# A change to a kernel

A Trainium2 kernel in raw Bass. Each change is traced through the code before it is run; then its result is given, and at the end why.

## The inputs

The reference program's inputs, by name, type and shape:

~~~text
L0_attn_x: float32 [4, 512, 128]
L0_attn_ln_g: float32 [128]
L0_attn_ln_b: float32 [128]
L0_attn_sq_w: float32 [128, 128]
L0_attn_sq_b: float32 [128]
L0_attn_srw_w: float32 [128, 128]
L0_attn_srw_b: float32 [128]
L0_attn_res_scale: float32 [1]
L0_attn_in_proj_w: float32 [128, 512]
L0_attn_conv_w: float32 [256, 4]
L0_attn_conv_b: float32 [256]
L0_attn_x_proj_w: float32 [256, 40]
L0_attn_dt_w: float32 [8, 256]
L0_attn_dt_b: float32 [256]
L0_attn_A_log: float32 [256, 16]
L0_attn_D: float32 [256]
L0_attn_out_proj_w: float32 [256, 128]
L0_ffn_w_gate: float32 [352, 128]
L0_ffn_w_up: float32 [352, 128]
L0_ffn_w_down: float32 [128, 352]
~~~

## The kernel

This version passes the check below. Parts that the changes do not touch are left out, as marked.

~~~python
import concourse.bass as bass
from concourse import mybir
from contextlib import ExitStack
def mamba_fp4_sandwich_kernel(nc, x_d, columns, sq_w, srw_w, in_proj_w, conv_w, x_proj_w, dt_w, out_proj_w,
                              w_gate, w_up, w_down, out_d):
    fp32 = mybir.dt.float32
    i32 = mybir.dt.int32
    ALU = mybir.AluOpType
    ACT = mybir.ActivationFunctionType
    AX = mybir.AxisListType
    B, L, DM = x_d.shape
    P = 128
    DI = in_proj_w.shape[1] // 2
    DT = DI // P
    NS = (columns.shape[1] - 5 - 3 * DT) // DT
    TAPS = conv_w.shape[1]
    R = dt_w.shape[0]
    NX = R + 2 * NS
    C = L // P
    F = w_gate.shape[0]
    FT = [(i, min(P, F - i)) for i in range(0, F, P)]
    NF = len(FT)
    BLK = 16
    LB = DM // BLK * C
    HB = F // BLK * C
    WW = 2 * NF * DM + F
    WB = WW // BLK
    EPS = 1e-5
    MAGIC = float(2 ** 22)
    FLOOR = 1.5 * MAGIC
    NUDGE = 1.0 + 2.0 ** -22
    HALF = NS * DT
    TURN, WEIGH, GATHER = 3, 4, 5
    HR = 4
    PLACE = dict(
        mom1=-34, rs1=-32, norm1=-31, rs2=-28, norm2=-27, taps=-27, hnT=-26, h1T=-25, sq=-24, hT=-23,
        conv0=-22, ug0=-18, conv1=-18, ug1=-14, u=-13, xp=-12, dtB=-11, cp=-7, Ct=-6, dp0=-10, xb0=-9,
        dp1=-9, xb1=-8, ax=-7, ex=-6, dd=-5, lg=-5, lc=-4, delta=-2, du=-1, z0=0, zg0=1, z1=2, zg1=3, zs=4,
        y_read=37, yg=38, op=40, y2T=41, sr=42, y3T=43, y3t=44, mom3=45, rs3=48, norm3=49, x1=50, mom4=51,
        rs4=53, norm4=54, hx=55, hfM=57, hfq=58, hfqd=59, hfqT=60, hfT=61,
        g0=62, th0=63, gd0=64, up0=63, ud0=65, g1=64, th1=65, gd1=66, up1=65, ud1=67, hx2_0=68, hM_0=70, hq_0=71,
        hqd_0=73, g2=66, th2=67, gd2=68, up2=67, ud2=69, g3=68, th3=69, gd3=70, up3=69, ud3=71,
        hx2_1=72, hM_1=74, hq_1=75, hqd_1=77,
        hqT0=78, hqTe0=79, hqT1=79, hqTe1=80, hqT2=80, hqTe2=81, down=82, mom5=84, rs5=86, norm5=87, o=88,
        w_scale=-21, w_magic=-19, w_round=-17, w_mult=-15, wT=-4, wTe=-3)
    FIRST = min(PLACE.values())
    LAST = HALF * (B - 1) + max(PLACE.values()) + 1
    READ_BY = dict(hnT="h1T", sq="hT", conv0="ug0", conv1="ug1", xp="dtB", cp="Ct", dp0="xb0", dp1="xb1", z0="zg0",
# ... lines 49 to 51 left out
    Y, DECAY, TURNED, SIDE = (0, 1), (2, 3), (4, 7), (5, 6)
    ALL = SIDE + Y + TURNED + DECAY
    def side_banks():
        until, place = {n: FIRST - 1 for n in ALL}, {}
        uses = [(HALF * b + PLACE[p], HALF * b + PLACE[r], p, b) for p, r in READ_BY.items() for b in range(B)]
        uses += [(PLACE["wT"], PLACE["wTe"], f"w{i}", 0) for i in range(3)]
        for start, end, p, b in sorted(uses):
            whole = (end < 0) or (b == B - 1 and PLACE.get(p, 0) >= PLACE["op"])
            n = min(ALL if whole else SIDE, key=lambda n: until[n])
            place[p, b], until[n] = n, end
        return place
    def due(h, piece):
        b, off = divmod(h - PLACE[piece], HALF)
        return [b] if off == 0 and 0 <= b < B else []
    ctx = ExitStack()
    with ctx:
        def sb(name, shape, dt=fp32):
            return ctx.enter_context(nc.sbuf_tensor(name, shape, dt))
        def sem(name):
            return ctx.enter_context(nc.semaphore(name))
        bank = [ctx.enter_context(nc.psum_tensor(f"bank{i}", [P, 512], fp32)) for i in range(8)]
# ... lines 73 to 89 left out
        ident = sb("ident", [P, P])
        minus_half = sb("minus_half", [P, C])
# ... lines 92 to 95 left out
        zs = sb("zs", [P, 2, DT, L])
        delta = sb("delta", [P, 2, DT, L])
        du = sb("du", [P, 2, DT, L])
        Ct = sb("Ct", [P, B, C, NS])
        dtBC = sb("dtBC", [NX, L])
        stats = sb("stats", [P, C, 6])
        mv = sb("mv", [P, B, C, 2])
        ve = sb("ve", [P, B, C])
        rstd = sb("rstd", [P, B, C])
        BR = 4
        Bbc = sb("Bbc", [P, 2, BR, L])
        scratch = nc.dram_tensor("b_rows", (B, NS, L), fp32, kind="Internal").ap()
        th = sb("th", [P, DT, L])
        half = sb("half", [P, DT, L])
        xb = sb("xb", [P, DT, L])
        ex = sb("ex", [P, DT, L])
        lg = sb("lg", [P, DT, L])
        dd = sb("dd", [P, DT, L])
        h1T = sb("h1T", [P, L])
        hT = sb("hT", [P, L])
# ... lines 116 to 121 left out
        hft = sb("hft", [P, L])
# ... lines 123 to 126 left out
        ht = sb("ht", [P, C * F])
        hqT = sb("hqT", [P, NF, L])
        wM, wt = hM[:, 0:WW], ht[:, 0:WW]
        amax = sb("amax", [P, max(HB, WB)])
        recip = sb("recip", [P, max(HB, WB)])
        nsc_hf = sb("nsc_hf", [P, LB])
        nsc_hh = sb("nsc_hh", [P, HB])
        nsc_w = sb("nsc_w", [P, WB])
# ... lines 135 to 137 left out
        names = ("cols_in sqw_in in_w_in par_in w_in out_done const_ready link_v link_g tap_ready a_ready "
                 "mv1 rs1 mv2 rs2 hn_ready hnT_ready h1T_ready sq_ready hT_ready conv_ready ug_ready u_ready "
                 "z_ready zg_ready zs_ready xp_ready dtB_ready cp_ready C_ready dp_ready xb_ready ax_ready "
                 "ex_ready lg_ready dd_ready lc_ready delta_ready du_ready "
                 "dA_ready dB_ready scan_done hT2_ready hc_ready hc_used y_read "
# ... lines 143 to 146 left out
        S = {n: sem(n) for n in names.split()}
# ... lines 148 to 150 left out
        turned = [bank[n] for n in TURNED]
        bank_of = side_banks()
        def flat(v):
            return v.rearrange("p a b -> p (a b)")
        def halves(v, j):
            return v[:, j * (C * F // 2):(j + 1) * (C * F // 2)]
        steps = range(FIRST, LAST + 1)
        x_v = x_d.rearrange("b (c p) d -> p b c d", p=P)
        out_v = out_d.rearrange("b (c p) d -> p b c d", p=P)
        xs_v = xs[:, :, :].rearrange("p (b c) d -> p b c d", c=C)
        h0_v = h0[:, :, :].rearrange("p (b c) d -> p b c d", c=C)
        hn_v = hn[:, :, :].rearrange("p (b c) d -> p b c d", c=C)
# ... lines 163 to 193 left out
        def _(pool):
            n = [0]
            def link(ins):
                n[0] += 1
                ins.then_inc(S["link_g"], 1)
                pool.wait_ge(S["link_g"], n[0])
# ... lines 200 to 205 left out
            nc.gpsimd.affine_select(out=ident[:, :], in_=ident[:, :], compare_op=ALU.not_equal, fill=1.0, base=0,
                                    pattern=[[-1, P]], channel_multiplier=1).then_inc(S["const_ready"], 1)
            def rsqrt(k, b):
                pool.wait_ge(S[f"mv{k}"], b + 1)
                nc.gpsimd.tensor_tensor(rstd[:, b, :], ve[:, b, :], minus_half[:, :], ALU.pow).then_inc(S[f"rs{k}"], 1)
            def times_blocks(v, neg_scale, blocks):
                vb = v.rearrange("p (k e) -> p k e", e=BLK)
                return nc.gpsimd.tensor_tensor(vb, vb, neg_scale.unsqueeze(2).broadcast_to([P, blocks, BLK]), ALU.mult)
            pool.wait_ge(S["const_ready"], 1)
            for h in steps:
                for b in due(h, "rs1"):
                    rsqrt(1, b)
                for b in due(h, "rs2"):
                    rsqrt(2, b)
                for b in due(h, "lc"):
                    pool.wait_ge(S["dd_ready"], b + 1)
                    pool.wait_ge(S["lg_ready"], b + 1)
                    link(nc.gpsimd.tensor_tensor(dd[:, :], ex[:, :], dd[:, :], ALU.subtract))
                    nc.gpsimd.tensor_tensor(lg[:, :], lg[:, :], dd[:, :], ALU.add).then_inc(S["lc_ready"], 1)
                for b in due(h, "du"):
                    pool.wait_ge(S["delta_ready"], b + 1)
                    if b >= 2:
                        pool.wait_ge(S["dB_ready"], NS * (b - 1))
                    nc.gpsimd.tensor_tensor(du[:, b % 2], delta[:, b % 2], u[:, b % 2],
                                            ALU.mult).then_inc(S["du_ready"], 1)
                if h % DT == 0 and 0 <= h < HALF * B:
# ... lines 232 to 240 left out
                    row = Bbc[:, load % 2, s % BR, :].unsqueeze(1).broadcast_to([P, DT, L])
                    nc.gpsimd.tensor_tensor(dB[:, k % HR], du[:, b % 2], row, ALU.mult).then_inc(S["dB_ready"], 1)
                if h == PLACE["w_mult"]:
                    pool.wait_ge(S["wq_ready"], 1)
                    times_blocks(wt, nsc_w[:, :], WB).then_inc(S["wqd_ready"], 1)
                for b in due(h, "yg"):
                    pool.wait_ge(S["y_read"], b + 1)
                    nc.gpsimd.tensor_tensor(u[:, b % 2], u[:, b % 2], zs[:, b % 2], ALU.mult).then_inc(S["yg_ready"], 1)
                for b in due(h, "rs3"):
                    rsqrt(3, b)
                for b in due(h, "x1"):
                    pool.wait_ge(S["ln3_ready"], b + 1)
                    nc.gpsimd.tensor_tensor(xs_v[:, b], xs_v[:, b], hn_v[:, b], ALU.add).then_inc(S["x1_ready"], 1)
                for b in due(h, "rs4"):
                    rsqrt(4, b)
                for b in due(h, "hfqd"):
                    pool.wait_ge(S["hfq_ready"], b + 1)
                    times_blocks(hft[:, :], nsc_hf[:, :], LB).then_inc(S["hfqd_ready"], 1)
                for j in range(2):
                    for b in due(h, f"hqd_{j}"):
                        pool.wait_ge(S["hq_ready"], 2 * b + j + 1)
                        times_blocks(halves(ht, j), nsc_hh[:, j * HB // 2:(j + 1) * HB // 2],
                                     HB // 2).then_inc(S["hqd_ready"], 1)
                for b in due(h, "rs5"):
                    rsqrt(5, b)
                for b in due(h, "o"):
                    pool.wait_ge(S["ln5_ready"], b + 1)
                    nc.gpsimd.tensor_tensor(hn_v[:, b], xs_v[:, b], hn_v[:, b], ALU.add).then_inc(S["o_ready"], 1)
        @block.scalar
        def _(act):
# ... lines 271 to 276 left out
            def decay(h):
                b, s, dt = h // HALF, h % HALF // DT, h % DT
                if h >= 2:
                    act.wait_ge(S["scan_done"], h - 1)
                nc.scalar.activation(dA_bank[h % 2][:, :], delta[:, b % 2, dt], ACT.Exp,
                                     scale=negA[:, dt, s:s + 1]).then_inc(S["dA_ready"], 1)
            def weigh(v):
                b, s, p = v // HALF, v % HALF // 2, v % 2
                k = v // 2
                act.wait_ge(S["hT2_ready"], v + 1)
                if k >= 2:
                    act.wait_ge(S["hc_used"], k - 1)
                for c in (2 * p, 2 * p + 1):
                    last = nc.scalar.activation(hc[:, k % 2, c], turned[v % 2][:, (c % 2) * DI:(c % 2 + 1) * DI],
                                                ACT.Copy, scale=Ct[:, b, c, s:s + 1])
                last.then_inc(S["hc_ready"], 1)
            for h in steps:
                if 0 <= h - WEIGH < HALF * B:
# ... lines 295 to 310 left out
                for dt in range(DT):
                    for b in due(h, f"ug{dt}"):
# ... lines 313 to 317 left out
                        nc.scalar.activation(half[:, dt], bank[bank_of[f"conv{dt}", b]][:, :], ACT.Identity,
                                             bias=convbh[:, dt:dt + 1], scale=0.5).then_inc(S["ug_ready"], 1)
                    for b in due(h, f"zg{dt}"):
                        act.wait_ge(S["z_ready"], DT * b + dt + 1)
                        act.wait_ge(S["u_ready"], b + 1)
# ... lines 323 to 403 left out
        def _(pe):
            def transposed(out, src, start=True, stop=True):
                m = src.shape[0]
                return nc.tensor.matmul(out, src, ident[0:m, 0:m], start=start, stop=stop, is_transpose=True)
            pe.wait_ge(S["const_ready"], 1)
            freed = {}
            def claim(n):
                if n in freed:
                    pe.wait_ge(*freed[n])
            def turn(v):
                k, p = divmod(v, 2)
                pe.wait_ge(S["scan_done"], DT * (k + 1))
                if v >= 2:
                    pe.wait_ge(S["hc_ready"], v - 1)
                for c in (2 * p, 2 * p + 1):
                    for dt in range(DT):
                        o = (c % 2) * DI + dt * P
                        last = transposed(turned[v % 2][:, o:o + P], hs[:, k % HR, dt, c * P:(c + 1) * P])
                last.then_inc(S["hT2_ready"], 1)
            def gather(v):
                k, p = divmod(v, 2)
                b, s = divmod(k, NS)
                pe.wait_ge(S["hc_ready"], v + 1)
                if s == 0 and p == 0 and b > 0:
                    pe.wait_ge(S["y_read"], b)
                for c in (2 * p, 2 * p + 1):
                    for dt in range(DT):
                        last = transposed(y_bank[dt][:, c * P:(c + 1) * P], hc[:, k % 2, c, dt * P:(dt + 1) * P],
                                          start=(s == 0 and c == 0), stop=(s == NS - 1 and c == C - 1))
                if p == 1:
                    last.then_inc(S["hc_used"], 1)
            for h in steps:
# ... lines 436 to 439 left out
                for b in due(h, "hnT"):
                    pe.wait_ge(S["hn_ready"], b + 1)
# ... lines 442 to 446 left out
                for b in due(h, "sq"):
                    pe.wait_ge(S["sqw_in"], 16)
                    pe.wait_ge(S["h1T_ready"], b + 1)
                    claim(bank_of["sq", b])
                    nc.tensor.matmul(bank[bank_of["sq", b]][:, :], sqw[:, :], h1T[:, :], start=True,
                                     stop=True).then_inc(S["sq_ready"], 1)
                    freed[bank_of["sq", b]] = (S["hT_ready"], b + 1)
                for dt in range(DT):
                    for lag in range(TAPS):
                        for b in due(h - lag, f"conv{dt}"):
                            if lag == 0:
                                pe.wait_ge(S["tap_ready"], 1)
                                pe.wait_ge(S["hT_ready"], b + 1)
                                claim(bank_of[f"conv{dt}", b])
                            last = nc.tensor.matmul(bank[bank_of[f"conv{dt}", b]][:, lag:L], tapw[:, TAPS - 1 - lag, dt * P:(dt + 1) * P],
# ... lines 462 to 465 left out
                for b in due(h, "xp"):
                    pe.wait_ge(S["par_in"], 16 * 4)
                    pe.wait_ge(S["u_ready"], b + 1)
                    claim(bank_of["xp", b])
                    for dt in range(DT):
                        last = nc.tensor.matmul(bank[bank_of["xp", b]][0:NX, :], xpw[:, dt], u[:, b % 2, dt],
# ... lines 472 to 481 left out
                for dt in range(DT):
                    for b in due(h, f"dp{dt}"):
                        pe.wait_ge(S["dtB_ready"], b + 1)
# ... lines 485 to 506 left out
                for b in due(h, "op"):
                    pe.wait_ge(S["yg_ready"], b + 1)
                    claim(bank_of["op", b])
                    for dt in range(DT):
                        last = nc.tensor.matmul(bank[bank_of["op", b]][:, :], outw[:, dt], u[:, b % 2, dt], start=(dt == 0),
                                                stop=(dt == DT - 1))
                    last.then_inc(S["op_ready"], 1)
                    freed[bank_of["op", b]] = (S["y2T_ready"], b + 1)
                for b in due(h, "sr"):
                    pe.wait_ge(S["y2T_ready"], b + 1)
                    claim(bank_of["sr", b])
                    nc.tensor.matmul(bank[bank_of["sr", b]][:, :], srww[:, :], y2T[:, :], start=True,
                                     stop=True).then_inc(S["sr_ready"], 1)
                    freed[bank_of["sr", b]] = (S["y3T_ready"], b + 1)
                for b in due(h, "y3t"):
                    pe.wait_ge(S["y3T_ready"], b + 1)
# ... lines 523 to 527 left out
                for b in due(h, "hfqT"):
                    pe.wait_ge(S["hfqd_ready"], b + 1)
# ... lines 530 to 534 left out
                for c in range(C):
                    for m, (piece, ready, read) in enumerate((("g", "g_ready", "g_read"), ("up", "up_ready", "up_read"))):
                        for b in due(h, f"{piece}{c}"):
                            n = bank_of[f"{piece}{c}", b]
                            pe.wait_ge(S["hfT_ready"], b + 1)
                            if m == 0 and c == 0:
                                pe.wait_ge(S["wT_read"], 2 + NF)
# ... lines 542 to 545 left out
                for i, (f, m) in enumerate(FT):
                    for b in due(h, f"hqT{i}"):
                        n = bank_of[f"hqT{i}", b]
                        pe.wait_ge(S["hqd_ready"], 2 * (b + 1))
                        claim(n)
                        for c in range(C):
# ... lines 552 to 554 left out
                for j in range(2):
                    for b in due(h - j, "down"):
                        if j == 0:
                            pe.wait_ge(S["hqT_read"], NF * (b + 1))
# ... lines 559 to 561 left out
                                last = nc.tensor.matmul(bank[bank_of["down", b]][:, c * P:(c + 1) * P],
                                                        hqT[0:m, i, c * P:(c + 1) * P], wdT[0:m, i, :],
                                                        start=(i == 0), stop=(i == NF - 1))
# ... lines 565 to 568 left out
        def _(dve):
            n = [0]
            def link(ins):
                n[0] += 1
                ins.then_inc(S["link_v"], 1)
                dve.wait_ge(S["link_v"], n[0])
            def moments_a(rows):
                for c in range(C // 2):
                    nc.vector.bn_stats(stats[:, c, :], rows(c))
            def moments_b(k, b, rows):
                for c in range(C // 2, C):
                    last = nc.vector.bn_stats(stats[:, c, :], rows(c))
                link(last)
                for c in range(C):
                    last = nc.vector.bn_aggr(mv[:, b, c, :], stats[:, c, :])
                link(last)
                nc.vector.tensor_scalar(ve[:, b, :], mv[:, b, :, 1], EPS, None, ALU.add).then_inc(S[f"mv{k}"], 1)
            def normed(k, b, rows, out):
                dve.wait_ge(S[f"rs{k}"], b + 1)
                for c in range(C):
                    last = nc.vector.tensor_scalar(out[:, c], rows(c), mv[:, b, c, 0:1], rstd[:, b, c:c + 1],
                                                   ALU.subtract, ALU.mult)
                return last
            def scales(v, blocks, neg_scale, unit):
                am, rc = amax[:, 0:blocks], recip[:, 0:blocks]
                link(nc.vector.tensor_reduce(am, v.rearrange("p (k e) -> p k e", e=BLK), AX.X, ALU.max,
                                             apply_absolute_value=True))
                nc.vector.tensor_scalar(rc, am, NUDGE / 6.0, 1e-12 * unit * NUDGE, ALU.mult, ALU.max)
                link(nc.vector.tensor_scalar(neg_scale, am, -1.0 / (6.0 * unit), -1e-12, ALU.mult, ALU.min))
                link(nc.vector.reciprocal(rc, rc))
            def scaled(v, blocks):
                vb = v.rearrange("p (k e) -> p k e", e=BLK)
                return nc.vector.tensor_tensor(vb, vb, recip[:, 0:blocks].unsqueeze(2).broadcast_to([P, blocks, BLK]),
                                               ALU.mult)
            def lifted(v, magic, t):
                return nc.vector.scalar_tensor_tensor(t, magic, FLOOR, v, ALU.max, ALU.add)
            def lowered(magic, t):
                return nc.vector.scalar_tensor_tensor(t, magic, FLOOR, t, ALU.max, ALU.subtract)
            for h in steps:
                for b in due(h, "y_read"):
# ... lines 609 to 612 left out
                    last.then_inc(S["y_read"], 1)
# ... lines 614 to 636 left out
                for b in due(h, "norm1"):
                    link(normed(1, b, lambda c: xs_v[:, b, c], h0_v[:, b]))
                for b in due(h - 1, "norm1"):
                    moments_a(lambda c: h0_v[:, b, c])
                for b in due(h - 2, "norm1"):
                    moments_b(2, b, lambda c: h0_v[:, b, c])
                for b in due(h, "norm2"):
                    normed(2, b, lambda c: h0_v[:, b, c], hn_v[:, b]).then_inc(S["hn_ready"], 1)
                for b in due(h, "hT"):
                    dve.wait_ge(S["sq_ready"], b + 1)
                    if b >= 1:
                        dve.wait_ge(S["z_ready"], DT * b)
                    nc.vector.scalar_tensor_tensor(hT[:, :], bank[bank_of["sq", b]][:, :], sqb[:, 0:1], h1T[:, :],
                                                   ALU.add, ALU.add).then_inc(S["hT_ready"], 1)
                for b in due(h, "u"):
                    dve.wait_ge(S["ug_ready"], DT * (b + 1))
                    if b >= 2:
                        dve.wait_ge(S["op_ready"], b - 1)
                    nc.vector.scalar_tensor_tensor(flat(u[:, b % 2]), flat(th[:, :, :]), 1.0, flat(half[:, :, :]),
                                                   ALU.add, ALU.mult).then_inc(S["u_ready"], 1)
                for b in due(h, "zs"):
                    dve.wait_ge(S["zg_ready"], DT * (b + 1))
                    if b >= 2:
                        dve.wait_ge(S["yg_ready"], b - 1)
                    nc.vector.scalar_tensor_tensor(flat(zs[:, b % 2]), flat(th[:, :, :]), 1.0, flat(half[:, :, :]),
                                                   ALU.add, ALU.mult).then_inc(S["zs_ready"], 1)
                for b in due(h, "ax"):
                    dve.wait_ge(S["xb_ready"], DT * (b + 1))
# ... lines 665 to 668 left out
                for b in due(h, "dd"):
                    dve.wait_ge(S["ex_ready"], b + 1)
                    nc.vector.tensor_scalar(dd[:, :, :], ex[:, :, :], 1.0, -1.0, ALU.add,
                                            ALU.add).then_inc(S["dd_ready"], 1)
                for b in due(h, "delta"):
                    dve.wait_ge(S["lc_ready"], b + 1)
                    if b >= 2:
                        dve.wait_ge(S["dA_ready"], HALF * (b - 1))
                        dve.wait_ge(S["du_ready"], b - 1)
                    nc.vector.scalar_tensor_tensor(flat(delta[:, b % 2]), flat(xb[:, :, :]), 0.0, flat(lg[:, :, :]),
                                                   ALU.max, ALU.add).then_inc(S["delta_ready"], 1)
# ... lines 680 to 692 left out
                    nc.vector.scalar_tensor_tensor(y3T[:, :], bank[bank_of["sr", b]][:, :], srwb[:, 0:1], y2T[:, :],
                                                   ALU.add, ALU.mult).then_inc(S["y3T_ready"], 1)
                for b in due(h, "mom3"):
                    dve.wait_ge(S["y3_ready"], b + 1)
                    nc.vector.scalar_tensor_tensor(flat(hn_v[:, b]), bank[bank_of["y3t", b]][:, :], rsc[:, 0:1],
                                                   flat(h0_v[:, b]), ALU.mult, ALU.add).then_inc(S["y3_read"], 1)
# ... lines 699 to 703 left out
                for b in due(h, "norm3"):
                    normed(3, b, lambda c: hn_v[:, b, c], hn_v[:, b]).then_inc(S["ln3_ready"], 1)
                for b in due(h, "mom4"):
                    dve.wait_ge(S["x1_ready"], b + 1)
                    moments_a(lambda c: xs_v[:, b, c])
                for b in due(h - 1, "mom4"):
# ... lines 710 to 718 left out
                for b in due(h, "hfq"):
# ... lines 720 to 722 left out
                    link(lifted(flat(hn_v[:, b]), hfM[:, :], hft[:, :]))
                    lowered(hfM[:, :], hft[:, :]).then_inc(S["hfq_ready"], 1)
                for c in range(C):
                    for b in due(h, f"gd{c}"):
# ... lines 727 to 740 left out
                for j in range(2):
# ... lines 742 to 753 left out
                    for b in due(h - 1, f"hq_{j}"):
                        lowered(halves(hM, j), halves(ht, j)).then_inc(S["hq_ready"], 1)
                for b in due(h, "mom5"):
                    dve.wait_ge(S["down_ready"], b + 1)
# ... lines 758 to 760 left out
                for b in due(h, "norm5"):
                    normed(5, b, lambda c: bank[bank_of["down", b]][:, c * P:(c + 1) * P], hn_v[:, b]).then_inc(S["ln5_ready"], 1)
_WEIGHTS = ["L0_attn_sq_w", "L0_attn_srw_w", "L0_attn_in_proj_w", "L0_attn_conv_w", "L0_attn_x_proj_w",
            "L0_attn_dt_w", "L0_attn_out_proj_w", "L0_ffn_w_gate", "L0_ffn_w_up", "L0_ffn_w_down"]
def kernel(**inputs):
    import numpy as _np
    import concourse.bacc as _bacc
    from concourse import mybir as _mybir
    from concourse.bass_utils import run_bass_kernel_spmd as _run
    P = 128
    def column(name):
        v = _np.asarray(inputs[f"L0_attn_{name}"])
        if v.size == 1:
            return _np.broadcast_to(v.reshape(1, 1), (P, 1))
        v = v.reshape(v.shape[0] // P, P, -1)
        return v.transpose(1, 0, 2).reshape(P, -1)
    columns = _np.concatenate([column(n) for n in ("ln_g", "ln_b", "sq_b", "srw_b", "res_scale", "conv_b", "dt_b",
                                                   "D", "A_log")], axis=1)
    nc = _bacc.Bacc("TRN2", target_bir_lowering=False, num_devices=1)
    arrays, args = {}, []
    for name, a in [("x", inputs["L0_attn_x"]), ("columns", columns)] + [(n, inputs[n]) for n in _WEIGHTS]:
        a = _np.ascontiguousarray(a)
        arrays[f"in_{name}"] = a
        args.append(nc.dram_tensor(f"in_{name}", a.shape, _mybir.dt.from_np(a.dtype), kind="ExternalInput").ap())
    out = nc.dram_tensor("out", arrays["in_x"].shape, _mybir.dt.float32, kind="ExternalOutput").ap()
    mamba_fp4_sandwich_kernel(nc, *args, out)
    return _run(nc, [arrays], core_ids=[0]).results[0]["out"]
~~~

## The check

Each version is built for the chip and then run in the instruction-level simulator with its race detector on. The run must end, and the outputs must be finite and agree with the reference within bounds. A version can fail by a data race, a semaphore race, a deadlock, NaN or inf, wrong values, a read of memory that it has not written, or a refusal by the build. The simulator fills memory that was never written with NaN and refuses most reads of bytes that still belong to an earlier tile.

## Change 1, to the kernel above

~~~diff
--- before.py
+++ after.py
@@ -26,6 +26,7 @@
     WW = 2 * NF * DM + F
     WB = WW // BLK
     EPS = 1e-5
+    EPS_BOTH = (1.0 + EPS, EPS * EPS)
     MAGIC = float(2 ** 22)
     FLOOR = 1.5 * MAGIC
     NUDGE = 1.0 + 2.0 ** -22
@@ -33,8 +34,8 @@
     TURN, WEIGH, GATHER = 3, 4, 5
     HR = 4
     PLACE = dict(
-        mom1=-34, rs1=-32, norm1=-31, rs2=-28, norm2=-27, taps=-27, hnT=-26, h1T=-25, sq=-24, hT=-23,
-        conv0=-22, ug0=-18, conv1=-18, ug1=-14, u=-13, xp=-12, dtB=-11, cp=-7, Ct=-6, dp0=-10, xb0=-9,
+        mom1=-31, rs1=-29, norm2=-28, norm1=-27, taps=-27, hnT=-26, h1T=-25, sq=-24, hT=-23,
+        conv0=-22, ug0=-18, conv1=-18, ug1=-14, u0=-16, u1=-13, xp=-12, dtB=-11, cp=-7, Ct=-6, dp0=-10, xb0=-9,
         dp1=-9, xb1=-8, ax=-7, ex=-6, dd=-5, lg=-5, lc=-4, delta=-2, du=-1, z0=0, zg0=1, z1=2, zg1=3, zs=4,
         y_read=37, yg=38, op=40, y2T=41, sr=42, y3T=43, y3t=44, mom3=45, rs3=48, norm3=49, x1=50, mom4=51,
         rs4=53, norm4=54, hx=55, hfM=57, hfq=58, hfqd=59, hfqT=60, hfT=61,
@@ -50,7 +51,8 @@
                    **{f"g{c}": f"gd{c}" for c in range(C)}, **{f"up{c}": f"ud{c}" for c in range(C)},
                    **{f"hqT{i}": f"hqTe{i}" for i in range(NF)})
     Y, DECAY, TURNED, SIDE = (0, 1), (2, 3), (4, 7), (5, 6)
-    ALL = SIDE + Y + TURNED + DECAY
+    ALL = SIDE + Y + DECAY + TURNED[:1]
+    WARM = dict(hnT=60, sq=4, conv0=10, xp=10, dp0=0, turn=20, op=30, sr=5, y3t=5, hfqT=60, g0=5, hqT0=40, down=5)
     def side_banks():
         until, place = {n: FIRST - 1 for n in ALL}, {}
         uses = [(HALF * b + PLACE[p], HALF * b + PLACE[r], p, b) for p, r in READ_BY.items() for b in range(B)]
@@ -88,7 +90,8 @@
         wguT = sb("wguT", [P, 2, F])
         wdT = sb("wdT", [P, NF, DM])
         ident = sb("ident", [P, P])
-        minus_half = sb("minus_half", [P, C])
+        minus_half = sb("minus_half", [P, 2 * C])
+        warm_act = sb("warm_act", [P, 1])
         xs = sb("xs", [P, B * C, DM])
         h0 = sb("h0", [P, B * C, DM])
         hn = sb("hn", [P, B * C, DM])
@@ -100,8 +103,8 @@
         dtBC = sb("dtBC", [NX, L])
         stats = sb("stats", [P, C, 6])
         mv = sb("mv", [P, B, C, 2])
-        ve = sb("ve", [P, B, C])
-        rstd = sb("rstd", [P, B, C])
+        ve = sb("ve", [P, B, 2 * C])
+        rstd = sb("rstd", [P, B, 2 * C])
         BR = 4
         Bbc = sb("Bbc", [P, 2, BR, L])
         scratch = nc.dram_tensor("b_rows", (B, NS, L), fp32, kind="Internal").ap()
@@ -136,10 +139,10 @@
         b_out = [sem(f"b_out{b}") for b in range(B)]
         b_in = [sem(f"b_in{i}") for i in range(2)]
         names = ("cols_in sqw_in in_w_in par_in w_in out_done const_ready link_v link_g tap_ready a_ready "
-                 "mv1 rs1 mv2 rs2 hn_ready hnT_ready h1T_ready sq_ready hT_ready conv_ready ug_ready u_ready "
+                 "mv1 rs1 hn_ready hnT_ready h1T_ready sq_ready hT_ready conv_ready ug_ready u_ready "
                  "z_ready zg_ready zs_ready xp_ready dtB_ready cp_ready C_ready dp_ready xb_ready ax_ready "
                  "ex_ready lg_ready dd_ready lc_ready delta_ready du_ready "
-                 "dA_ready dB_ready scan_done hT2_ready hc_ready hc_used y_read "
+                 "dA_ready dB_ready scan_done hT2_ready hc_ready hc_used y_read y_last "
                  "yg_ready op_ready y2T_ready sr_ready y3T_ready y3_ready y3_read mv3 rs3 ln3_ready x1_ready mv4 "
                  "rs4 hx_ready hfM_ready hfq_ready hfqd_ready hfqT_ready hfT_ready g_ready th_ready g_read "
                  "up_ready up_read hx2_ready hM_ready hq_ready hqd_ready hqT_ready hqT_read down_ready mv5 rs5 "
@@ -154,6 +157,9 @@
             return v.rearrange("p a b -> p (a b)")
         def halves(v, j):
             return v[:, j * (C * F // 2):(j + 1) * (C * F // 2)]
+        def times_blocks(engine, v, neg_scale, blocks):
+            vb = v.rearrange("p (k e) -> p k e", e=BLK)
+            return engine.tensor_tensor(vb, vb, neg_scale.unsqueeze(2).broadcast_to([P, blocks, BLK]), ALU.mult)
         steps = range(FIRST, LAST + 1)
         x_v = x_d.rearrange("b (c p) d -> p b c d", p=P)
         out_v = out_d.rearrange("b (c p) d -> p b c d", p=P)
@@ -206,23 +212,24 @@
             nc.gpsimd.affine_select(out=ident[:, :], in_=ident[:, :], compare_op=ALU.not_equal, fill=1.0, base=0,
                                     pattern=[[-1, P]], channel_multiplier=1).then_inc(S["const_ready"], 1)
             def rsqrt(k, b):
+                n = 2 * C if k == 1 else C
                 pool.wait_ge(S[f"mv{k}"], b + 1)
-                nc.gpsimd.tensor_tensor(rstd[:, b, :], ve[:, b, :], minus_half[:, :], ALU.pow).then_inc(S[f"rs{k}"], 1)
-            def times_blocks(v, neg_scale, blocks):
-                vb = v.rearrange("p (k e) -> p k e", e=BLK)
-                return nc.gpsimd.tensor_tensor(vb, vb, neg_scale.unsqueeze(2).broadcast_to([P, blocks, BLK]), ALU.mult)
+                nc.gpsimd.tensor_tensor(rstd[:, b, 0:n], ve[:, b, 0:n], minus_half[:, 0:n],
+                                        ALU.pow).then_inc(S[f"rs{k}"], 1)
             pool.wait_ge(S["const_ready"], 1)
             for h in steps:
                 for b in due(h, "rs1"):
                     rsqrt(1, b)
-                for b in due(h, "rs2"):
-                    rsqrt(2, b)
                 for b in due(h, "lc"):
+                    if b == 0:
+                        continue
                     pool.wait_ge(S["dd_ready"], b + 1)
                     pool.wait_ge(S["lg_ready"], b + 1)
                     link(nc.gpsimd.tensor_tensor(dd[:, :], ex[:, :], dd[:, :], ALU.subtract))
                     nc.gpsimd.tensor_tensor(lg[:, :], lg[:, :], dd[:, :], ALU.add).then_inc(S["lc_ready"], 1)
                 for b in due(h, "du"):
+                    if b == 0:
+                        continue
                     pool.wait_ge(S["delta_ready"], b + 1)
                     if b >= 2:
                         pool.wait_ge(S["dB_ready"], NS * (b - 1))
@@ -242,28 +249,39 @@
                     nc.gpsimd.tensor_tensor(dB[:, k % HR], du[:, b % 2], row, ALU.mult).then_inc(S["dB_ready"], 1)
                 if h == PLACE["w_mult"]:
                     pool.wait_ge(S["wq_ready"], 1)
-                    times_blocks(wt, nsc_w[:, :], WB).then_inc(S["wqd_ready"], 1)
+                    times_blocks(nc.gpsimd, wt, nsc_w[:, :], WB).then_inc(S["wqd_ready"], 1)
                 for b in due(h, "yg"):
+                    if b == B - 1:
+                        continue
                     pool.wait_ge(S["y_read"], b + 1)
-                    nc.gpsimd.tensor_tensor(u[:, b % 2], u[:, b % 2], zs[:, b % 2], ALU.mult).then_inc(S["yg_ready"], 1)
+                    nc.gpsimd.tensor_tensor(u[:, b % 2], u[:, b % 2], zs[:, b % 2],
+                                            ALU.mult).then_inc(S["yg_ready"], DT)
                 for b in due(h, "rs3"):
                     rsqrt(3, b)
                 for b in due(h, "x1"):
+                    if b == B - 1:
+                        continue
                     pool.wait_ge(S["ln3_ready"], b + 1)
                     nc.gpsimd.tensor_tensor(xs_v[:, b], xs_v[:, b], hn_v[:, b], ALU.add).then_inc(S["x1_ready"], 1)
                 for b in due(h, "rs4"):
                     rsqrt(4, b)
                 for b in due(h, "hfqd"):
+                    if b == B - 1:
+                        continue
                     pool.wait_ge(S["hfq_ready"], b + 1)
-                    times_blocks(hft[:, :], nsc_hf[:, :], LB).then_inc(S["hfqd_ready"], 1)
+                    times_blocks(nc.gpsimd, hft[:, :], nsc_hf[:, :], LB).then_inc(S["hfqd_ready"], 1)
                 for j in range(2):
                     for b in due(h, f"hqd_{j}"):
+                        if b == B - 1 and j == 1:
+                            continue
                         pool.wait_ge(S["hq_ready"], 2 * b + j + 1)
-                        times_blocks(halves(ht, j), nsc_hh[:, j * HB // 2:(j + 1) * HB // 2],
+                        times_blocks(nc.gpsimd, halves(ht, j), nsc_hh[:, j * HB // 2:(j + 1) * HB // 2],
                                      HB // 2).then_inc(S["hqd_ready"], 1)
                 for b in due(h, "rs5"):
                     rsqrt(5, b)
                 for b in due(h, "o"):
+                    if b == B - 1:
+                        continue
                     pool.wait_ge(S["ln5_ready"], b + 1)
                     nc.gpsimd.tensor_tensor(hn_v[:, b], xs_v[:, b], hn_v[:, b], ALU.add).then_inc(S["o_ready"], 1)
         @block.scalar
@@ -290,6 +308,8 @@
                     last = nc.scalar.activation(hc[:, k % 2, c], turned[v % 2][:, (c % 2) * DI:(c % 2 + 1) * DI],
                                                 ACT.Copy, scale=Ct[:, b, c, s:s + 1])
                 last.then_inc(S["hc_ready"], 1)
+            act.wait_ge(S["const_ready"], 1)
+            nc.scalar.activation(warm_act[:, :], minus_half[:, 0:1], ACT.Exp)
             for h in steps:
                 if 0 <= h - WEIGH < HALF * B:
                     weigh(h - WEIGH)
@@ -319,7 +339,7 @@
                                              bias=convbh[:, dt:dt + 1], scale=0.5).then_inc(S["ug_ready"], 1)
                     for b in due(h, f"zg{dt}"):
                         act.wait_ge(S["z_ready"], DT * b + dt + 1)
-                        act.wait_ge(S["u_ready"], b + 1)
+                        act.wait_ge(S["u_ready"], DT * (b + 1))
                         nc.scalar.activation(th[:, dt], bank[bank_of[f"z{dt}", b]][:, :], ACT.Tanh, scale=0.5)
                         nc.scalar.activation(half[:, dt], bank[bank_of[f"z{dt}", b]][:, :], ACT.Copy,
                                              scale=0.5).then_inc(S["zg_ready"], 1)
@@ -410,8 +430,14 @@
             def claim(n):
                 if n in freed:
                     pe.wait_ge(*freed[n])
+            def keep_warm(piece, b):
+                if b in ((0,) if PLACE.get(piece, 0) < HALF else (B - 1,)):
+                    for _ in range(WARM[piece]):
+                        transposed(turned[-1][:, 0:P], ident[:, :])
             def turn(v):
                 k, p = divmod(v, 2)
+                if v == 0:
+                    keep_warm("turn", 0)
                 pe.wait_ge(S["scan_done"], DT * (k + 1))
                 if v >= 2:
                     pe.wait_ge(S["hc_ready"], v - 1)
@@ -438,6 +464,7 @@
                 if 0 <= h - GATHER < HALF * B:
                     gather(h - GATHER)
                 for b in due(h, "hnT"):
+                    keep_warm("hnT", b)
                     pe.wait_ge(S["hn_ready"], b + 1)
                     claim(bank_of["hnT", b])
                     for c in range(C):
@@ -445,6 +472,7 @@
                     last.then_inc(S["hnT_ready"], 1)
                     freed[bank_of["hnT", b]] = (S["h1T_ready"], b + 1)
                 for b in due(h, "sq"):
+                    keep_warm("sq", b)
                     pe.wait_ge(S["sqw_in"], 16)
                     pe.wait_ge(S["h1T_ready"], b + 1)
                     claim(bank_of["sq", b])
@@ -455,6 +483,8 @@
                     for lag in range(TAPS):
                         for b in due(h - lag, f"conv{dt}"):
                             if lag == 0:
+                                if dt == 0:
+                                    keep_warm("conv0", b)
                                 pe.wait_ge(S["tap_ready"], 1)
                                 pe.wait_ge(S["hT_ready"], b + 1)
                                 claim(bank_of[f"conv{dt}", b])
@@ -464,10 +494,11 @@
                                 last.then_inc(S["conv_ready"], 1)
                                 freed[bank_of[f"conv{dt}", b]] = (S["ug_ready"], DT * b + dt + 1)
                 for b in due(h, "xp"):
+                    keep_warm("xp", b)
                     pe.wait_ge(S["par_in"], 16 * 4)
-                    pe.wait_ge(S["u_ready"], b + 1)
                     claim(bank_of["xp", b])
                     for dt in range(DT):
+                        pe.wait_ge(S["u_ready"], DT * b + dt + 1)
                         last = nc.tensor.matmul(bank[bank_of["xp", b]][0:NX, :], xpw[:, dt], u[:, b % 2, dt],
                                                 start=(dt == 0), stop=(dt == DT - 1))
                     last.then_inc(S["xp_ready"], 1)
@@ -481,6 +512,8 @@
                     freed[bank_of["cp", b]] = (S["C_ready"], b + 1)
                 for dt in range(DT):
                     for b in due(h, f"dp{dt}"):
+                        if dt == 0:
+                            keep_warm("dp0", b)
                         pe.wait_ge(S["dtB_ready"], b + 1)
                         claim(bank_of[f"dp{dt}", b])
                         nc.tensor.matmul(bank[bank_of[f"dp{dt}", b]][:, :], dtw[:, dt * P:(dt + 1) * P], dtBC[0:R, :],
@@ -505,20 +538,23 @@
                         last.then_inc(S["wT_ready"], 1)
                         freed[n] = (S["wT_read"], s + 1 if s < 2 else 2 + NF)
                 for b in due(h, "op"):
-                    pe.wait_ge(S["yg_ready"], b + 1)
+                    keep_warm("op", b)
                     claim(bank_of["op", b])
                     for dt in range(DT):
+                        pe.wait_ge(S["yg_ready"], DT * b + dt + 1)
                         last = nc.tensor.matmul(bank[bank_of["op", b]][:, :], outw[:, dt], u[:, b % 2, dt], start=(dt == 0),
                                                 stop=(dt == DT - 1))
                     last.then_inc(S["op_ready"], 1)
                     freed[bank_of["op", b]] = (S["y2T_ready"], b + 1)
                 for b in due(h, "sr"):
+                    keep_warm("sr", b)
                     pe.wait_ge(S["y2T_ready"], b + 1)
                     claim(bank_of["sr", b])
                     nc.tensor.matmul(bank[bank_of["sr", b]][:, :], srww[:, :], y2T[:, :], start=True,
                                      stop=True).then_inc(S["sr_ready"], 1)
                     freed[bank_of["sr", b]] = (S["y3T_ready"], b + 1)
                 for b in due(h, "y3t"):
+                    keep_warm("y3t", b)
                     pe.wait_ge(S["y3T_ready"], b + 1)
                     claim(bank_of["y3t", b])
                     for c in range(C):
@@ -526,6 +562,7 @@
                     last.then_inc(S["y3_ready"], 1)
                     freed[bank_of["y3t", b]] = (S["y3_read"], b + 1)
                 for b in due(h, "hfqT"):
+                    keep_warm("hfqT", b)
                     pe.wait_ge(S["hfqd_ready"], b + 1)
                     claim(bank_of["hfqT", b])
                     for c in range(C):
@@ -538,6 +575,7 @@
                             n = bank_of[f"{piece}{c}", b]
                             pe.wait_ge(S["hfT_ready"], b + 1)
                             if m == 0 and c == 0:
+                                keep_warm("g0", b)
                                 pe.wait_ge(S["wT_read"], 2 + NF)
                             claim(n)
                             nc.tensor.matmul(bank[n][:, 0:F], hfT[:, c * P:(c + 1) * P], wguT[:, m, :], start=True,
@@ -545,6 +583,8 @@
                             freed[n] = (S[read], b * C + c + 1)
                 for i, (f, m) in enumerate(FT):
                     for b in due(h, f"hqT{i}"):
+                        if i == 0:
+                            keep_warm("hqT0", b)
                         n = bank_of[f"hqT{i}", b]
                         pe.wait_ge(S["hqd_ready"], 2 * (b + 1))
                         claim(n)
@@ -555,6 +595,7 @@
                 for j in range(2):
                     for b in due(h - j, "down"):
                         if j == 0:
+                            keep_warm("down", b)
                             pe.wait_ge(S["hqT_read"], NF * (b + 1))
                             claim(bank_of["down", b])
                         for c in (2 * j, 2 * j + 1):
@@ -582,11 +623,14 @@
                 for c in range(C):
                     last = nc.vector.bn_aggr(mv[:, b, c, :], stats[:, c, :])
                 link(last)
-                nc.vector.tensor_scalar(ve[:, b, :], mv[:, b, :, 1], EPS, None, ALU.add).then_inc(S[f"mv{k}"], 1)
-            def normed(k, b, rows, out):
+                if k == 1:
+                    nc.vector.tensor_scalar(ve[:, b, C:], mv[:, b, :, 1], *EPS_BOTH, ALU.mult, ALU.add)
+                nc.vector.tensor_scalar(ve[:, b, 0:C], mv[:, b, :, 1], EPS, None, ALU.add).then_inc(S[f"mv{k}"], 1)
+            def normed(k, b, rows, out, first=0):
                 dve.wait_ge(S[f"rs{k}"], b + 1)
                 for c in range(C):
-                    last = nc.vector.tensor_scalar(out[:, c], rows(c), mv[:, b, c, 0:1], rstd[:, b, c:c + 1],
+                    last = nc.vector.tensor_scalar(out[:, c], rows(c), mv[:, b, c, 0:1],
+                                                   rstd[:, b, first + c:first + c + 1],
                                                    ALU.subtract, ALU.mult)
                 return last
             def scales(v, blocks, neg_scale, unit):
@@ -610,7 +654,13 @@
                     for dt in range(DT):
                         last = nc.vector.scalar_tensor_tensor(u[:, b % 2, dt], u[:, b % 2, dt], dsk[:, dt:dt + 1],
                                                               y_bank[dt][:, :], ALU.mult, ALU.add)
-                    last.then_inc(S["y_read"], 1)
+                        if b == B - 1:
+                            last.then_inc(S["y_last"], 1)
+                            dve.wait_ge(S["y_last"], dt + 1)
+                            nc.vector.tensor_tensor(u[:, b % 2, dt], u[:, b % 2, dt], zs[:, b % 2, dt],
+                                                    ALU.mult).then_inc(S["yg_ready"], 1)
+                    if b < B - 1:
+                        last.then_inc(S["y_read"], 1)
                 if 0 <= h < HALF * B:
                     k, dt = divmod(h, DT)
                     dve.wait_ge(S["dA_ready"], h + 1)
@@ -634,30 +684,27 @@
                     moments_a(lambda c: xs_v[:, b, c])
                 for b in due(h - 1, "mom1"):
                     moments_b(1, b, lambda c: xs_v[:, b, c])
+                for b in due(h, "norm2"):
+                    normed(1, b, lambda c: xs_v[:, b, c], hn_v[:, b], C).then_inc(S["hn_ready"], 1)
                 for b in due(h, "norm1"):
-                    link(normed(1, b, lambda c: xs_v[:, b, c], h0_v[:, b]))
-                for b in due(h - 1, "norm1"):
-                    moments_a(lambda c: h0_v[:, b, c])
-                for b in due(h - 2, "norm1"):
-                    moments_b(2, b, lambda c: h0_v[:, b, c])
-                for b in due(h, "norm2"):
-                    normed(2, b, lambda c: h0_v[:, b, c], hn_v[:, b]).then_inc(S["hn_ready"], 1)
+                    normed(1, b, lambda c: xs_v[:, b, c], h0_v[:, b])
                 for b in due(h, "hT"):
                     dve.wait_ge(S["sq_ready"], b + 1)
                     if b >= 1:
                         dve.wait_ge(S["z_ready"], DT * b)
                     nc.vector.scalar_tensor_tensor(hT[:, :], bank[bank_of["sq", b]][:, :], sqb[:, 0:1], h1T[:, :],
                                                    ALU.add, ALU.add).then_inc(S["hT_ready"], 1)
-                for b in due(h, "u"):
-                    dve.wait_ge(S["ug_ready"], DT * (b + 1))
-                    if b >= 2:
-                        dve.wait_ge(S["op_ready"], b - 1)
-                    nc.vector.scalar_tensor_tensor(flat(u[:, b % 2]), flat(th[:, :, :]), 1.0, flat(half[:, :, :]),
-                                                   ALU.add, ALU.mult).then_inc(S["u_ready"], 1)
+                for dt in range(DT):
+                    for b in due(h, f"u{dt}"):
+                        dve.wait_ge(S["ug_ready"], DT * b + dt + 1)
+                        if b >= 2:
+                            dve.wait_ge(S["op_ready"], b - 1)
+                        nc.vector.scalar_tensor_tensor(u[:, b % 2, dt], th[:, dt], 1.0, half[:, dt],
+                                                       ALU.add, ALU.mult).then_inc(S["u_ready"], 1)
                 for b in due(h, "zs"):
                     dve.wait_ge(S["zg_ready"], DT * (b + 1))
                     if b >= 2:
-                        dve.wait_ge(S["yg_ready"], b - 1)
+                        dve.wait_ge(S["yg_ready"], DT * (b - 1))
                     nc.vector.scalar_tensor_tensor(flat(zs[:, b % 2]), flat(th[:, :, :]), 1.0, flat(half[:, :, :]),
                                                    ALU.add, ALU.mult).then_inc(S["zs_ready"], 1)
                 for b in due(h, "ax"):
@@ -668,10 +715,24 @@
                                             0x7FFFFFFF, None, ALU.bitwise_and).then_inc(S["ax_ready"], 1)
                 for b in due(h, "dd"):
                     dve.wait_ge(S["ex_ready"], b + 1)
+                    if b == 0:
+                        link(nc.vector.tensor_scalar(dd[:, :, :], ex[:, :, :], 1.0, None, ALU.add))
+                        link(nc.vector.scalar_tensor_tensor(flat(dd[:, :, :]), flat(dd[:, :, :]), -1.0,
+                                                            flat(ex[:, :, :]), ALU.add, ALU.subtract))
+                        nc.vector.scalar_tensor_tensor(flat(dd[:, :, :]), flat(xb[:, :, :]), 0.0, flat(dd[:, :, :]),
+                                                       ALU.max, ALU.subtract).then_inc(S["lc_ready"], 1)
+                        continue
                     nc.vector.tensor_scalar(dd[:, :, :], ex[:, :, :], 1.0, -1.0, ALU.add,
                                             ALU.add).then_inc(S["dd_ready"], 1)
                 for b in due(h, "delta"):
                     dve.wait_ge(S["lc_ready"], b + 1)
+                    if b == 0:
+                        dve.wait_ge(S["lg_ready"], 1)
+                        nc.vector.tensor_tensor(delta[:, 0], dd[:, :, :], lg[:, :, :],
+                                                ALU.add).then_inc(S["delta_ready"], 1)
+                        dve.wait_ge(S["delta_ready"], 1)
+                        nc.vector.tensor_tensor(du[:, 0], delta[:, 0], u[:, 0], ALU.mult).then_inc(S["du_ready"], 1)
+                        continue
                     if b >= 2:
                         dve.wait_ge(S["dA_ready"], HALF * (b - 1))
                         dve.wait_ge(S["du_ready"], b - 1)
@@ -703,6 +764,9 @@
                     moments_b(3, b, lambda c: hn_v[:, b, c])
                 for b in due(h, "norm3"):
                     normed(3, b, lambda c: hn_v[:, b, c], hn_v[:, b]).then_inc(S["ln3_ready"], 1)
+                    if b == B - 1:
+                        dve.wait_ge(S["ln3_ready"], b + 1)
+                        nc.vector.tensor_tensor(xs_v[:, b], xs_v[:, b], hn_v[:, b], ALU.add).then_inc(S["x1_ready"], 1)
                 for b in due(h, "mom4"):
                     dve.wait_ge(S["x1_ready"], b + 1)
                     moments_a(lambda c: xs_v[:, b, c])
@@ -722,6 +786,9 @@
                         dve.wait_ge(S["hfqT_ready"], b)
                     link(lifted(flat(hn_v[:, b]), hfM[:, :], hft[:, :]))
                     lowered(hfM[:, :], hft[:, :]).then_inc(S["hfq_ready"], 1)
+                    if b == B - 1:
+                        dve.wait_ge(S["hfq_ready"], b + 1)
+                        times_blocks(nc.vector, hft[:, :], nsc_hf[:, :], LB).then_inc(S["hfqd_ready"], 1)
                 for c in range(C):
                     for b in due(h, f"gd{c}"):
                         ci = b * C + c
@@ -753,6 +820,11 @@
                         link(lifted(halves(hh, j), halves(hM, j), halves(ht, j)))
                     for b in due(h - 1, f"hq_{j}"):
                         lowered(halves(hM, j), halves(ht, j)).then_inc(S["hq_ready"], 1)
+                        if b == B - 1 and j == 1:
+                            dve.wait_ge(S["hq_ready"], 2 * (b + 1))
+                            dve.wait_ge(S["hqd_ready"], 2 * b + 1)
+                            times_blocks(nc.vector, halves(ht, j), nsc_hh[:, j * HB // 2:(j + 1) * HB // 2],
+                                         HB // 2).then_inc(S["hqd_ready"], 1)
                 for b in due(h, "mom5"):
                     dve.wait_ge(S["down_ready"], b + 1)
                     moments_a(lambda c: bank[bank_of["down", b]][:, c * P:(c + 1) * P])
@@ -760,6 +832,9 @@
                     moments_b(5, b, lambda c: bank[bank_of["down", b]][:, c * P:(c + 1) * P])
                 for b in due(h, "norm5"):
                     normed(5, b, lambda c: bank[bank_of["down", b]][:, c * P:(c + 1) * P], hn_v[:, b]).then_inc(S["ln5_ready"], 1)
+                    if b == B - 1:
+                        dve.wait_ge(S["ln5_ready"], b + 1)
+                        nc.vector.tensor_tensor(hn_v[:, b], xs_v[:, b], hn_v[:, b], ALU.add).then_inc(S["o_ready"], 1)
 _WEIGHTS = ["L0_attn_sq_w", "L0_attn_srw_w", "L0_attn_in_proj_w", "L0_attn_conv_w", "L0_attn_x_proj_w",
             "L0_attn_dt_w", "L0_attn_out_proj_w", "L0_ffn_w_gate", "L0_ffn_w_up", "L0_ffn_w_down"]
 def kernel(**inputs):
~~~

### Trace

1. The diff in order:
   - `EPS_BOTH` is added.
   - `PLACE` moves `mom1`, `rs1`, `norm1`, `norm2`, drops `rs2`, and splits `u` into `u0` and `u1`.
   - `ALL` loses bank 7. `WARM` is added.
   - `minus_half`, `ve` and `rstd` double in width. `warm_act` is new.
   - Semaphores `mv2` and `rs2` go, and `y_last` comes.
   - `times_blocks` takes an engine argument.
   - Pool skips `lc` and `du` at b=0. At b=B-1 it skips `yg`, `x1`, `hfqd`, `hqd_1` and `o`. `yg_ready` now rises by `DT`.
   - ScalarE gains a warm-up Exp, and its `zg` wait on `u_ready` is rescaled.
   - PE gains `keep_warm` into `turned[-1]`, plus per-dt waits in `xp` and `op`.
   - VectorE gets the fused norm, per-dt `u`, and its own work for the pieces that Pool skips.

2. Fused norm. With variance v, the first norm leaves mean 0 and variance v/(v+e). The product of the two factors is (v(1+e)+e²)^-1/2. `ve[:, b, C:]` gets v*(1+EPS)+EPS*EPS, and `rsqrt(1, b)` covers 2C columns. `norm2` reads `rstd` at C+c and `norm1` reads it at c, both after `rs1`. The algebra agrees, and each `rstd` column read is written first.

3. Does dropping the `link` around `norm1` expose `h0`? The printed reader is `mom3`, after `y3_ready`. PE raises that only after a chain through `hT_ready` and `u_ready`, which VectorE increments after the `h0` write. That wait chain covers the read.

4. Stats overlap. Assume HALF=32, which agrees with `y_read=37` coming one step after the last gather at offset 36. Modulo 32, `mom1` falls at 1 and 2, `mom3` uses `stats` at 14 and 15, `mom4` falls at 19 and 20, `mom5` at 20 and 21. The new `mom1` slots meet no other use of `stats`.

5. Bank placement with seven banks, in `ALL` order 5,6,0,1,2,3,4:
   - hnT takes 5, sq 6, conv0 0, conv1 1, xp 2, dp0 3, dp1 4, cp 5.
   - w0, w1, w2 take 6, 0, 1, ending at -3.
   - At the last batch the oldest banks are 2 (-11), 3 (-9), 4 (-8), so `op` gets bank 2.

   Could the first `op` matmul, released after dt=0 alone, overwrite `y_bank[1]` while VectorE still reads it? Bank 2 is a decay bank, not a Y bank. Its scans precede the y read on VectorE, so the early start hits nothing live.

6. `keep_warm` writes bank 7, which ScalarE reads in `weigh`. The pieces with `PLACE` below HALF run it at b=0 and negative h, before any `turn`. The others run at b=B-1, from h=HALF*(B-1)+40. By then PE has passed `pe.wait_ge(S["hc_ready"], v + 1)` for the last v, so ScalarE has finished with bank 7. Ident is behind `const_ready`.

7. `yg_ready`. Pool adds 2 for each b<B-1, and VectorE adds 1 twice at the end. PE waits for `DT * b + dt + 1`. Can VectorE's increments meet a wait meant for Pool's? VectorE's last y read needs gathers that PE issues after its `op` wait for B-2, so the two incrementers are ordered. The Trainium skill speaks of compute semaphores incrementing by 1. Nothing printed shows a step of 2 being refused, so that stays a small doubt.

8. `y_read` is no longer incremented at b=B-1. The gather waits for at most B-1, and B-1 increments remain. The counts match.

9. The b=0 softplus. VectorE writes dd=ex+1, then (dd-1)-ex, both linked, then max(xb,0)-dd with `.then_inc(S["lc_ready"], 1)`. `delta` waits `lc_ready` 1 and `lg_ready` 1 and adds `lg`. This equals the old sum up to rounding. `du` follows a wait on `delta_ready` 1, and `du_ready` reaches 1. The values are sound.

10. Which counters did the old b=0 path raise? `lc_ready`, `delta_ready` and `du_ready` are all still raised once. The old `dd` line ended in `.then_inc(S["dd_ready"], 1)`. The new b=0 branch increments `link_v` twice and `lc_ready` once, then runs `continue`, so it never touches `dd_ready`. After batch 0, `dd_ready` is 0.

11. Does the waiter allow for that? On Pool, `lc` skips b=0, but for b=1 the line is still `pool.wait_ge(S["dd_ready"], b + 1)`, a wait for 2. VectorE's `dd` at b=1, h=27, raises `dd_ready` from 0 to 1. Pool stops at h=28 waiting for 2.

12. Could the next batch supply the missing unit? `dd` for b=2 is at h=59. VectorE must first pass `delta` for b=1 at h=30, which is `dve.wait_ge(S["lc_ready"], 2)`. `lc_ready` is 1 from b=0, and the second unit is Pool's, behind its blocked wait. VectorE stops at h=30 and never reaches h=59. With B=2 there is no later `dd` at all, and the total stays 1. The cycle is Pool on `dd_ready`, VectorE on `lc_ready`.

13. Could an omitted line raise `dd_ready`? The diff adds none, and in the passing code a second incrementer would have made the b+1 wait meet early. `B` itself is not written as a number in the kernel; the inputs list `L0_attn_x` as [4, 512, 128]. The two-slot buffers and the `b >= 2` branches make more than one batch the natural reading, and with B=1 the wait would not exist.

14. Remaining moved work at b=B-1. `x1`, `hfqd`, `hqd_1` and `o` each raise the counter that Pool raised, after a wait on their own producer. `hqd_1` also waits `hqd_ready` 2b+1, which orders the two incrementers. `u_ready` is rescaled at both printed readers: `zg` waits `DT*(b+1)` and `xp` waits `DT*b+dt+1`. No second fault appears.

15. Weighing: banks, norms and tail transfers hold on the printed lines. The missing `dd_ready` unit is met on every schedule at batch 1 and precedes all tail code. The forecast is a stop, with Pool waiting for `dd_ready` 2 and VectorE for `lc_ready` 2.

Verdict before the run: it deadlocks (chance of passing: 4 in 100).

### Result

The version deadlocked.

~~~text
DeadlockException: Deadlock detected!
simulate(): machine quiescent with 6 timeline(s) still parked — deadlock:
  Core 0: DVE waits for PL, PL waits for DVE.
  Core 0: DVE is stuck at I-3783 (EventSemaphore, just before kernel.py:671): dB_ready (Sem148) is 14 and must be >= 15. PL I-171 (TensorTensor, kernel.py:249) would add 1, but comes 3 instructions after I-166, where PL is stuck; 49 more instructions would add to it.
  Core 0: PL is stuck at I-166 (EventSemaphore, just before kernel.py:228): dd_ready (Sem143) is 1 and must be >= 2. DVE I-3971 (TensorScalarPtr, kernel.py:725) would add 1, but comes 116 instructions after I-3783, where DVE is stuck; 1 more instruction would add to it.
  Core 0: ACT is stuck at I-614 (Activation, kernel.py:299): scan_done (Sem149) is 28 and must be >= 29. DVE I-3784 (TensorScalarPtr, kernel.py:671) would add 1, but comes 1 instruction after I-3783, where DVE is stuck; 99 more instructions would add to it.
  Core 0: SP is stuck at I-80 (DMACopy, kernel.py:189): dB_ready (Sem148) is 14 and must be >= 16. PL I-171 (TensorTensor, kernel.py:249) would add 1, but comes 3 instructions after I-166, where PL is stuck; 49 more instructions would add to it.
  Core 0: PE is stuck at I-1932 (EventSemaphore, just before kernel.py:427): scan_done (Sem149) is 28 and must be >= 30. DVE I-3784 (TensorScalarPtr, kernel.py:671) would add 1, but comes 1 instruction after I-3783, where DVE is stuck; 99 more instructions would add to it.
~~~

## Trying a fix

Step 10 found it: the b=0 branch never raises `dd_ready`. Pool is stuck at `dd_ready` 1 of 2, and VectorE on `dB_ready` 14 of 15 behind it. One `dd_ready` unit is owed; supplying it in VectorE's branch keeps every `b + 1` count valid.

~~~diff
--- before.py
+++ after.py
@@ -718,6 +718,8 @@
                     if b == 0:
                         link(nc.vector.tensor_scalar(dd[:, :, :], ex[:, :, :], 1.0, None, ALU.add))
-                        link(nc.vector.scalar_tensor_tensor(flat(dd[:, :, :]), flat(dd[:, :, :]), -1.0,
-                                                            flat(ex[:, :, :]), ALU.add, ALU.subtract))
+                        nc.vector.scalar_tensor_tensor(flat(dd[:, :, :]), flat(dd[:, :, :]), -1.0,
+                                                       flat(ex[:, :, :]), ALU.add,
+                                                       ALU.subtract).then_inc(S["dd_ready"], 1)
+                        dve.wait_ge(S["dd_ready"], 1)
                         nc.vector.scalar_tensor_tensor(flat(dd[:, :, :]), flat(xb[:, :, :]), 0.0, flat(dd[:, :, :]),
                                                        ALU.max, ALU.subtract).then_inc(S["lc_ready"], 1)
~~~

The second b=0 instruction now raises `dd_ready`, and VectorE waits for that unit before reading `dd`, so the dependency that `link` guarded stays guarded. At b=1 the total is 2, which frees Pool. Later increments follow VectorE's own wait, so no count races. The helper `link` counts its own calls, so dropping one shifts nothing. The risk is that the tail code, never reached so far, or left-out waits hide a second fault. Chance of passing: 84 in 100.

The patched version passed the check.

The run confirms that the missing unit was the fault and that nothing behind it fails this check; the patched version was not run on a chip. It cures: `dd_ready` rises once at b=0, and VectorE's wait on it replaces the one that `link` made. No overlap or part of the change is given up. The first b=0 instruction could have carried the unit instead, with the same kind of wait.

## Why change 1 failed

The deciding rule comes from the code: a `wait_ge` value must not exceed the increments that can be made while that wait is still blocked. Before the change VectorE raised the counter in every batch, b=0 included, which protected Pool's wait. The Trainium skill's page "Debugging Trainium Hangs" lists unsatisfiable semaphore waits as a cause of hangs, so a chip would hang too (not run).

The trace in hindsight. The forecast was right, and steps 10 and 11 decided it.

Step 12 is false in "VectorE stops at h=30" and "VectorE on `lc_ready`". VectorE stops at h=28, on `dB_ready` 15, because Pool's `dB` product follows the blocked `lc` in its loop. Step 15 repeats the slip with "VectorE for `lc_ready` 2".

Step 6 is false in "at b=0 and negative h" for the `turn` piece, which runs at v=0, so at h=3 (`TURN`), just before the first turn.

The message bears out step 13's reading: `scan_done` 28 plus 100 gives 128, so B=4 with step 4's HALF=32, and the failing version's `dd_ready` could total only 3 over four batches. The patched version keeps the `yg_ready` step of `DT` and passes, so step 7's doubt about the build closes.

To carry over. When a change makes one trip of a loop skip an increment, recount every remaining wait on that semaphore, and find the partner's first blocked wait in loop order.
